# A change to a kernel

A Trainium2 kernel in raw Bass. Each change is traced through the code before it is run; then its result is given, and at the end why.

## The inputs

The reference program's inputs, by name, type and shape:

~~~text
L0_attn_x: float32 [1, 4096, 256]
L0_attn_W_in: float32 [4384, 256]
L0_attn_b_in: float32 [4384]
L0_attn_conv_w: float32 [2304, 4]
L0_attn_dt_bias: float32 [32]
L0_attn_A_log: float32 [32]
L0_attn_D: float32 [32]
L0_attn_norm_w: float32 [2048]
L0_attn_W_out: float32 [256, 2048]
L0_attn_b_out: float32 [256]
L0_ffn_w_gate: float32 [16, 256]
L0_ffn_w1_e: float32 [16, 128, 256]
L0_ffn_w3_e: float32 [16, 128, 256]
L0_ffn_w2_e: float32 [16, 256, 128]
L0_ffn_w1_s: float32 [256, 256]
L0_ffn_w3_s: float32 [256, 256]
L0_ffn_w2_s: float32 [256, 256]
L1_attn_Wq: float32 [256, 256]
L1_attn_gq: float32 [256]
L1_attn_bq: float32 [256]
L1_attn_Wk: float32 [256, 256]
L1_attn_gk: float32 [256]
L1_attn_bk: float32 [256]
L1_attn_Wv: float32 [256, 256]
L1_attn_gv: float32 [256]
L1_attn_bv: float32 [256]
L1_attn_Wp: float32 [256, 256]
L1_attn_bp: float32 [256]
L1_ffn_Wg: float32 [8, 256]
L1_ffn_W1: float32 [8, 512, 256]
L1_ffn_W2: float32 [8, 512, 256]
L1_ffn_W3: float32 [8, 256, 512]
~~~

## The kernel

This version passes the check below. Parts that the changes do not touch are left out, as marked.

~~~python
import numpy as np
import concourse.bass as bass
from concourse import mybir
from contextlib import ExitStack
F32 = mybir.dt.float32
I32 = mybir.dt.int32
ALU = mybir.AluOpType
ACT = mybir.ActivationFunctionType
AX = mybir.AxisListType
ds = bass.ds
P = 128
S, D = 4096, 256
# ... lines 13 to 18 left out
H, HP, N = 32, 64, 128
INTER = H * HP
CH = INTER // P
CC = CH + 2
TAPS = 4
TB = 2
BLK = TB * P
NB = S // BLK
NQ = 4
HQ = H // NQ
CQ = CH // NQ
GW = HQ * HP
STEPS = TB * NQ
# ... lines 32 to 35 left out
E0, K0, F0, GR0, TG0 = 16, 4, 128, 4, 2
# ... lines 37 to 56 left out
    def inside(self, total):
        return 0 <= self.n < total
# ... lines 59 to 62 left out
def pipeline(total, drain, body):
    for n in range(total + drain):
        body(Step(n))
def reached(eng, sem, step, ring=0, per=1):
    at = step.back(ring)
    if at.n >= 0:
        eng.wait_ge(sem, at.n * per + per)
def landed(eng, sems, step, ring=0):
    at = step.back(ring)
# ... lines 72 to 75 left out
        self.eng, self.sem, self.count = eng, sem, 0
# ... lines 77 to 80 left out
def bcast(ap, n):
    return ap.unsqueeze(2).to_broadcast([ap.shape[0], ap.shape[1], n])
def middle(ap, n):
    return ap.unsqueeze(1).to_broadcast([ap.shape[0], n, ap.shape[1]])
# ... lines 85 to 107 left out
def constants(nc, top, sem):
    sb = lambda n, s, d=F32: top.enter_context(nc.sbuf_tensor(n, s, d))
    k = {
        "ident": sb("ident", [P, P]),
        "upto": sb("upto", [P, P]),
        "before": sb("before", [P, P]),
# ... lines 114 to 116 left out
    with nc.Block() as block:
        @block.gpsimd
        def _(pool):
            nc.gpsimd.memset(k["ident"][:], 0.0).then_inc(zeroed, 1)
            nc.gpsimd.memset(k["upto"][:], 1.0).then_inc(zeroed, 1)
# ... lines 122 to 130 left out
class Shared:
    def __init__(self, nc, ctx, sem, xnT, w13s, w2s, sh_dram):
        sb = lambda n, s, d=F32: ctx.enter_context(nc.sbuf_tensor("f_" + n, s, d))
# ... lines 134 to 141 left out
    def up(self, pe, j):
        g, c = divmod(j, 2)
        for bank, off, done, kept in ((self.h1, 0, self.s_up1, self.s_silu), (self.h3, FS, self.s_up3, self.s_kept)):
            if j:
                pe.wait_ge(kept, j)
# ... lines 147 to 187 left out
def norm_phase(nc, sem, tag, k, xs, x_dram, xnT, rows, w_small, small, ns, loads, blank, xn, s_row, bias_dt, u, z, s_weights):
    ctx = ExitStack()
    sb = lambda n, s, d=F32: ctx.enter_context(nc.sbuf_tensor(tag + n, s, d))
    ps = lambda n: ctx.enter_context(nc.psum_tensor(tag + n, [P, GT], F32))
    with ctx:
# ... lines 193 to 204 left out
        with nc.Block() as block:
            @block.sync
            def _(sp):
# ... lines 208 to 211 left out
                def step(s):
# ... lines 213 to 218 left out
            def _(dve):
# ... lines 220 to 234 left out
                def invert(part):
                    at = slice(part * T // PARTS, (part + 1) * T // PARTS)
# ... lines 237 to 240 left out
                def step(s):
# ... lines 242 to 254 left out
                    if q.inside(NG):
                        reached(dve, s_q, q)
                        nc.vector.tensor_copy(small[:, ds(q.n * BIG, BIG), :],
                                              q_ps[:].rearrange("p (t c) -> p t c", t=BIG)[:, :, 0:ns]).then_inc(s_qc, 1)
                pipeline(NG, LATE, step)
            @block.gpsimd
            def _(pool):
# ... lines 262 to 265 left out
                for g in range(NG):
                    at = slice(g * BIG, (g + 1) * BIG)
                    pool.wait_ge(s_qc, g + 1)
                    link(v.tensor_tensor(u[:, at, :], small[:, at, E0:SM0], middle(bias_dt[:, 0, :], BIG), ALU.add))
# ... lines 270 to 272 left out
            def _(act):
                def root(part):
                    at = slice(part * T // PARTS, (part + 1) * T // PARTS)
                    act.wait_ge(s_small, 7 * part + 7)
                    nc.scalar.activation(tmp[:, at], var[:, at], ACT.Sqrt).then_inc(s_std, 1)
                def step(s):
# ... lines 279 to 281 left out
                    if g.inside(NG):
                        reached(act, s_t, g)
                        for c in range(KD):
                            ins = nc.scalar.activation(xnT[:, c, ds(g.n * GT, GT)], t_ps[c][:], ACT.Copy)
# ... lines 286 to 294 left out
                pipeline(NG, 2, step)
            @block.tensor
            def _(pe):
                def step(s):
# ... lines 299 to 307 left out
                    if p.inside(NG):
                        reached(pe, s_pc, p, 1)
                        reached(pe, s_tc, p)
                        for c in range(KD):
                            ins = nc.tensor.matmul(p_ps[:], w_small[:, c, :], xnT[:, c, ds(p.n * GT, GT)],
# ... lines 313 to 322 left out
                pipeline(NG, 3, step)
def ranks(nc, link, dst, src, n, buf):
    v = nc.vector
    for e in range(n):
        one = src[:, :, e:e + 1]
        if e + 1 < n:
            ins = v.tensor_tensor(buf[:, :, e + 1:, e], one.to_broadcast([P, T, n - 1 - e]), src[:, :, e + 1:], ALU.is_ge)
        if e:
            ins = v.tensor_tensor(buf[:, :, :e, e], one.to_broadcast([P, T, e]), src[:, :, :e], ALU.is_gt)
    link(ins)
    link(v.tensor_reduce(dst, buf[:], AX.X, ALU.add))
def route_phase(nc, sem, k, small, posi, pay, etab_i, decay, s_blank, s_row, shared):
    ctx = ExitStack()
    e_n, k_n, nt = E0, K0, NT0
    M = E0 // GR0
    C8 = TG0 * M
    sb = lambda n, s, d=F32: ctx.enter_context(nc.sbuf_tensor("r0_" + n, s, d))
    ps = lambda n: ctx.enter_context(nc.psum_tensor("r0_" + n, [P, GT], F32))
    with ctx, Semaphores(nc, sem) as own:
        sc, sel, wgt, rank, pos, tmp, incl = (sb(n, [P, T, e_n]) for n in ("sc", "sel", "wgt", "rank", "pos", "rtmp", "incl"))
        cmp = sb("cmp", [P, T, C8, C8])
        gs, grank, pair, allowed, cum = (sb(n, [P, T, GR0]) for n in ("gs", "grank", "pair", "gsel", "gcum"))
# ... lines 345 to 347 left out
        row = sb("row", [P, T])
# ... lines 349 to 362 left out
        with nc.Block() as block:
# ... lines 364 to 371 left out
                    nc.tensor.matmul(within[:, 0:W], k["before"][:], flat, start=True, stop=True)
# ... lines 373 to 388 left out
            def _(dve):
# ... lines 390 to 392 left out
                extra["middle"](dve)
                s4 = sc[:].rearrange("p t (g m) -> p t g m", m=M)
                link(v.tensor_tensor(gs[:], s4[:, :, :, 0], s4[:, :, :, 1], ALU.add))
                for a, b in ((0, 2), (0, 3), (1, 2), (1, 3), (2, 3)):
                    link(v.tensor_tensor(pair[:], s4[:, :, :, a], s4[:, :, :, b], ALU.add))
                    link(v.tensor_tensor(gs[:], gs[:], pair[:], ALU.max))
# ... lines 399 to 414 left out
                for j, dst in enumerate((r4, w4)):
# ... lines 416 to 423 left out
                link(v.tensor_reduce(row[:], wgt[:], AX.X, ALU.add))
                link(v.tensor_scalar(row[:], row[:], 1e-6, None, ALU.add))
                link(v.reciprocal(row[:], row[:]))
                link(v.tensor_tensor(wgt[:], wgt[:], bcast(row[:], e_n), ALU.mult))
# ... lines 428 to 441 left out
                link(v.scalar_tensor_tensor(pos[:], middle(base[:], T), float(P), pos[:], ALU.mult, ALU.add))
# ... lines 443 to 450 left out
                link(v.tensor_tensor(ecmp[:], middle(endt[:], JC), bcast(jf[:], e_n), ALU.is_le))
                link(v.tensor_reduce(ef[:], ecmp[:], AX.X, ALU.add))
                link(v.tensor_scalar(etab_i[:], ef[:], float(e_n - 1), None, ALU.min))
def decay_work(nc, ctx, sem, k, small, u, z, a_log, dt, tabs, acum_dram, eacum_dram, w_out, norm_col, s_sh, big,
               within, totals, side):
    sb = lambda n, s, d=F32: ctx.enter_context(nc.sbuf_tensor(n, s, d))
    ps = lambda n: ctx.enter_context(nc.psum_tensor(n, [P, GT], F32))
    e = sb("dt_e", [P, T, H])
    z2 = small[:].rearrange("p t c -> p (t c)")[:, 0:T * H].rearrange("p (t h) -> p t h", h=H)
    acc = e
    ea = sb("exp_a", [P, H])
# ... lines 462 to 466 left out
    s_e, s_adt, s_sum, s_sumk, s_rows, s_rowc, s_exp, s_st, s_k, s_rec, s_rowe = (sem("dt_" + n) for n in (
        "exp", "adt", "sums", "sums_kept", "rows", "rows_kept", "exps", "stored", "diff", "reciprocal", "rows_exped"))
    s_far = sem("dt_far_set")
    s_big = [sem(f"big_weights{n}") for n in range(len(big))]
    cols = T * H // 2
# ... lines 472 to 478 left out
    def middle_of_vector(dve):
# ... lines 480 to 493 left out
        link(v.scalar_tensor_tensor(u[:], dt[:], -1.0, middle(ea[:], T), ALU.mult, ALU.mult))
        dve.sem_inc(s_adt, 1)
    def vector(dve):
        dve.wait_ge(s_sumk, 2)
        nc.vector.tensor_tensor(tabs[:, :, 1, :], tabs[:, :, 2, :], tabs[:, :, 0, :], ALU.add).then_inc(s_k, 1)
    def scalar(act, scores):
        a = nc.scalar.activation
        a(e[:], z[:], ACT.Exp).then_inc(s_e, 1)
        a(ea[:], a_log[:], ACT.Exp).then_inc(s_e, 1)
        scores()
        for j in range(UPS):
            if j == SUMS:
                for n in range(2):
                    act.wait_ge(s_sum, n + 1)
                    a(half(tabs[:, :, 0, :], n), sum_ps[:].rearrange("p (t h) -> p t h", h=H), ACT.Copy, scale=-1.0)
                    a(half(tabs[:, :, 2, :], n), tot_ps[:].rearrange("p (t h) -> p t h", h=H), ACT.Copy).then_inc(s_sumk, 1)
# ... lines 510 to 512 left out
                a(rowsE, rowsT, ACT.Exp).then_inc(s_rowe, 1)
# ... lines 514 to 516 left out
            if j == COUNT - 1:
                act.wait_ge(s_big[0], 16)
                for c in range(CH):
                    a(w_out[:, c, :], w_out[:, c, :], ACT.Copy, scale=norm_col[:, c:c + 1])
        side.keep_down(act, UPS // 2 - 1)
        act.wait_ge(s_k, 1)
        a(tabs[:, :, 1:3, :].rearrange("p t a h -> p t (a h)"),
          tabs[:, :, 1:3, :].rearrange("p t a h -> p t (a h)"), ACT.Exp).then_inc(s_exp, 1)
    def tensor(pe, count):
        flat = u[:].rearrange("p t h -> p (t h)")
        pe.wait_ge(s_sh, 48)
        for j in range(UPS):
            if j == SUMS:
                pe.wait_ge(s_adt, 1)
                for n in range(2):
                    if n:
                        pe.wait_ge(s_sumk, n)
                    nc.tensor.matmul(sum_ps[:], k["upto"][:], flat[:, n * cols:(n + 1) * cols], start=True, stop=True)
                    nc.tensor.matmul(tot_ps[:], k["ones"][:], flat[:, n * cols:(n + 1) * cols], start=True, stop=True).then_inc(s_sum, 1)
                    for g in range(BIG):
                        at = n * BIG + g
                        ins = nc.tensor.matmul(row_ps[n][:, g * P:(g + 1) * P], flat[:, at * P:(at + 1) * P], k["upto"][:],
                                               start=True, stop=True)
                    ins.then_inc(s_rows, 1)
            side.up(pe, j)
# ... lines 542 to 547 left out
    def sync(sp):
# ... lines 549 to 551 left out
        for b in range(1, VB):
            sp.dma_start(acum_dram.rearrange("t q b h l -> (t q) b h l")[:, b, :, 0:b * VW],
                         far[:, :, 0:b * VW].to_broadcast([P, HQ, b * VW])).then_inc(s_st, 16)
# ... lines 555 to 569 left out
    return {"gpsimd": gpsimd, "middle": middle_of_vector, "vector": vector, "scalar": scalar,
            "tensor": tensor, "sync": sync}
class Events:
    def __init__(self, sem, per, base=0):
        self.sem, self.per, self.base = sem, per, base
    def wait(self, eng, i, n):
# ... lines 576 to 588 stand in the diff
    sb = lambda n, s, d=F32: ctx.enter_context(nc.sbuf_tensor("m_" + n, s, d))
    OLD = TAPS - 1
    PW = BLK + OLD
    with ctx:
        cv = sb("cv", [P, 6, BLK])
        hT = sb("hT", [P, CC, BLK])
# ... lines 595 to 604 stand in the diff
        hdd = sb("hdd", [P, 2, GW])
        state = sb("state", [P, INTER])
        sq = sb("sq", [P, 2, CQ, P])
        sqacc = sb("sqacc", [P, TB, CQ, P])
        sqf = sb("sqf", [P, TB, P])
        bsum, wsum = sb("bsum", [P, CC]), sb("wsum", [P, OLD, CC])
        early = sb("early", [P, OLD, CC])
        mo = sb("mo", [P, TB, D])
        xrow = sb("xrow", [P, TB, K0, RW])
        bank = lambda n: ctx.enter_context(nc.psum_tensor("m_" + n, [P, GT], F32))
        hp, gp, up, tr, out_ps = [bank("hp0"), bank("hp1")], bank("gp"), bank("up"), bank("tr"), bank("out")
# ... lines 616 to 619 left out
        hproj, heva, tapped = ev("h_projected", CC), ev("h_kept", CC), ev("tapped", CC * OLD)
        silued = ev("silued", CC // 2)
        gproj, gkept = ev("g_projected", CH), ev("g_kept", CH)
        turned, turn_kept = ev("turned", CC), ev("turn_kept", CC)
        ta_done, tb_done, c_copied = ev("sums_copied", 1), ev("decays_copied", 1), ev("c_copied", 1)
        exped, mixed, scaled = ev("exped", STEPS), ev("mixed", STEPS), ev("c_scaled", STEPS)
        off, upd, diag = ev("off_done", STEPS), ev("update_done", STEPS), ev("diag_done", STEPS)
        y3d, gated = ev("y3_done", STEPS), ev("gated", STEPS)
        grown, hddd, aged = ev("state_grown", STEPS), ev("hdd_done", STEPS), ev("state_aged", STEPS)
        squared, summed = ev("squared", STEPS), ev("squares_summed", STEPS - TB)
        outd, mok = ev("out_done", STEPS), ev("mo_kept", 1)
        ss_done, ss_kept, folded = ev("ss_done", 1), ev("ss_kept", 1), ev("squares_folded", 2 * TB)
        s_ar = [sem(f"m_rows_loaded{n}") for n in range(4)]
        s_er = [sem(f"m_decay_rows_loaded{n}") for n in range(TB)]
# ... lines 634 to 638 left out
        rows_e = eacum_dram.rearrange("t h l -> t (h l)")
        def fresh(q):
            first = [0, 1] if q == 0 else []
            own = [conv_of(q * CQ + c) for c in range(CQ)]
            soon = first + own[:2]
            return soon + [None] * (4 - len(soon)), own[2:]
        with nc.Block() as block:
            @block.sync
            def _(sp):
                def token_rows(i, t):
                    if i:
                        sp.wait_ge(s_scat[t], i * (K0 * 16))
                    row = tokens(rows, i * TB + t)
                    sp.dma_start(xrow[:, t, :, 0:D], row.to_broadcast([P, K0, D])).then_inc(s_row[t], 16)
                    sp.dma_start(xrow[:, t, :, D:RW].bitcast(I32), pay[:, i * TB + t]).then_inc(s_row[t], 16)
                def row_matrix(n):
                    if n >= NB * STEPS:
                        return
                    i, s = divmod(n, STEPS)
                    q, t = divmod(s, TB)
                    diag.wait(sp, i, s - 3)
                    for b in range(VB):
# ... lines 661 to 668 stand in the diff
                        token_rows(0, 0)
                    if q == 1:
                        token_rows(i, 1)
                    if q == NQ - 1 and i + 1 < NB:
                        token_rows(i + 1, 0)
                    if i == 0 and q == 0:
                        row_matrix(0)
                        row_matrix(1)
                        sp.dma_start(etab_dram.rearrange("(c p) -> p c", p=P), etab_i[:], allow_slow_non_contiguous=True).then_inc(s_et, 16)
# ... lines 678 to 690 stand in the diff
                sp.wait_ge(s_mo, NB * 16 + 16)
            @block.gpsimd
            def _(pool):
                g = nc.gpsimd
                g.memset(state[:], 0.0).then_inc(s_init, 1)
                pool.wait_ge(s_init, 1)
                def scale(i, q, t):
                    s = q * TB + t
                    pool.wait_ge(s_er[t], (i * NQ + q) * 16 + 16)
                    c_copied.wait(pool, i, 1)
                    g.tensor_tensor(er[:, t], er[:, t], middle(cT[:, t * P:(t + 1) * P], HQ), ALU.mult).then_inc(scaled.sem, 1)
                def weigh(i, q, t):
                    s = q * TB + t
                    turn_kept.wait(pool, i, 2 + (q + 1) * CQ)
                    tb_done.wait(pool, i, 1)
# ... lines 706 to 718 stand in the diff
                        return
                    squared.wait(pool, i, s + 1)
                    summed.wait(pool, i, s - 3)
                    g.tensor_tensor(sqacc[:, t], sqacc[:, t], sq[:, s % 2], ALU.add).then_inc(summed.sem, 1)
                def fold_squares(i, t):
                    summed.wait(pool, i, STEPS - 2 * TB + t + 1)
                    half = sqacc[:, t, 0:CQ // 2]
                    g.tensor_tensor(half, half, sqacc[:, t, CQ // 2:CQ], ALU.add).then_inc(folded.sem, 1)
# ... lines 727 to 758 stand in the diff
            @block.scalar
            def _(act):
                a = nc.scalar.activation
                act.wait_ge(s_bias, 1)
                def first_tap(i, n):
                    c = chunk_of(n)
                    hproj.wait(act, i, n + 1)
                    silued.wait(act, i, n // 2 - 2)
                    a(cv[:, n % 6, :], hp[n % 2][:, OLD:PW], ACT.Identity, bias=bsum[:, c:c + 1],
                      scale=conv[:, c, OLD:TAPS]).then_inc(heva.sem, 1)
                def silu(i, q, pair):
                    n = pair * 2
                    tapped.wait(act, i, (n + 2) * OLD)
                    if pair:
                        y3d.wait(act, i, (q + 1) * TB - STEPS)
                    else:
                        turned.wait(act, i, 2 - CC)
                        c_copied.wait(act, i, 0)
                    a(hT[:, n:n + 2, :], cv[:, n % 6:n % 6 + 2, :], ACT.Silu).then_inc(silued.sem, 1)
                def gate(i, q, c):
                    gproj.wait(act, i, q * CQ + c + 1)
                    outd.wait(act, i, (q - 1) * TB)
                    squared.wait(act, i, (q - 1) * TB)
                    cc = q * CQ + c
                    a(gT[:, q % 2 * CQ + c, :], gp[:, 0:BLK], ACT.Silu, bias=bias[:, cc:cc + 1]).then_inc(gkept.sem, 1)
                def square(i, q, t):
                    s = q * TB + t
                    gated.wait(act, i, s + 1)
                    src = gT[:, q % 2 * CQ:(q % 2 + 1) * CQ, t * P:(t + 1) * P]
                    if q:
# ... lines 789 to 795 stand in the diff
                    if heads[0] == 0:
                        act.wait_ge(s_ar[s % 4], (i * 2 + s // 4 + 1) * 16 * VB)
# ... lines 798 to 808 stand in the diff
                        silu(*u, u[1] * 2 + 1)
                    for c in range(CQ):
                        if u:
                            gate(*u, c)
                            if c == 0:
# ... lines 814 to 837 stand in the diff
            @block.vector
            def _(dve):
                v_ = nc.vector
                link = Chain(dve, s_dve)
                b, w_ = bias[:, CH:CH + CC], lambda j: conv[:, :, j]
                link(v_.tensor_tensor(wsum[:, 0, :], w_(0), w_(1), ALU.add))
                link(v_.tensor_tensor(wsum[:, 1, :], wsum[:, 0, :], w_(2), ALU.add))
                link(v_.tensor_tensor(wsum[:, 2, :], wsum[:, 1, :], w_(3), ALU.add))
                link(v_.tensor_tensor(early[:, 0, :], b, wsum[:, 1, :], ALU.mult))
                link(v_.tensor_tensor(early[:, 1, :], b, wsum[:, 0, :], ALU.mult))
                link(v_.tensor_tensor(early[:, 2, :], b, w_(0), ALU.mult))
                link(v_.tensor_tensor(bsum[:], b, wsum[:, 2, :], ALU.mult))
                dve.sem_inc(s_bias, 1)
                def taps(i, n):
# ... lines 852 to 854 left out
                    if i == 0:
                        fix = v_.tensor_tensor(o[:, 0:OLD], o[:, 0:OLD], early[:, :, c], ALU.subtract)
                        link(fix)
                    for j in range(OLD):
                        if j:
                            tapped.wait(dve, i, n * OLD + j)
                        v_.scalar_tensor_tensor(o, hp[n % 2][:, j:j + BLK], conv[:, c, j:j + 1], o,
                                                ALU.mult, ALU.add).then_inc(tapped.sem, 1)
                def mix(i, q, t):
# ... lines 864 to 870 stand in the diff
                    turned.wait(dve, i, cc + 3)
                    diag.wait(dve, i, (q - 1) * TB)
                    hddd.wait(dve, i, (q - 1) * TB)
                    v_.tensor_tensor(hdt[:, q % 2, :, c * P:(c + 1) * P].rearrange("p t (h d) -> p t h d", d=HP),
                                     tr[:, 0:BLK].rearrange("p (t h d) -> p t h d", t=TB, d=HP),
                                     dt[:, ds(i * TB, TB), 2 * cc:2 * cc + 2].unsqueeze(3)
                                     .to_broadcast([P, TB, 2, HP]), ALU.mult).then_inc(turn_kept.sem, 1)
                def grow(i, q, t):
                    s = q * TB + t
                    upd.wait(dve, i, s + 1)
                    aged.wait(dve, i, s + 1)
                    cols = slice(q * GW, (q + 1) * GW)
                    v_.tensor_tensor(state[:, cols], state[:, cols], up[:], ALU.add).then_inc(grown.sem, 1)
                def finish(i, q, t):
                    s = q * TB + t
                    diag.wait(dve, i, s + 1)
                    gated.wait(dve, i, s)
                    for c in range(CQ):
                        cc, cols = q * CQ + c, slice(c * P, (c + 1) * P)
                        ins = v_.scalar_tensor_tensor(y1[:, cols], hT[:, conv_of(cc), t * P:(t + 1) * P],
                                                      d_col[:, cc:cc + 1], yt[s % 2][:, cols], ALU.mult, ALU.add)
                    ins.then_inc(y3d.sem, 1)
                    y3d.wait(dve, i, s + 1)
# ... lines 894 to 921 stand in the diff
                        if soon[c] is not None:
# ... lines 923 to 936 stand in the diff
                mm = nc.tensor.matmul
                def project(i, n):
                    tapped.wait(pe, i, (n - 1) * OLD)
                    col = (CH + chunk_of(n)) * P
                    for kd in range(KD):
                        ins = mm(hp[n % 2][:, 0:PW], w_proj[:, kd, col:col + P], xpad[:, kd, ds(i * BLK, PW)],
                                 start=kd == 0, stop=kd == KD - 1)
                    ins.then_inc(hproj.sem, 1)
                def project_gate(i, q, c):
                    cc = q * CQ + c
                    gkept.wait(pe, i, cc)
                    for kd in range(KD):
                        ins = mm(gp[:, 0:BLK], w_proj[:, kd, cc * P:(cc + 1) * P], xpad[:, kd, ds(i * BLK + OLD, BLK)],
                                 start=kd == 0, stop=kd == KD - 1)
                    ins.then_inc(gproj.sem, 1)
                def turn(i, n):
                    turn_kept.wait(pe, i, n)
                    silued.wait(pe, i, n // 2 + 1 if n >= 2 else 1)
                    for t in range(TB):
                        rows = slice(t * P, (t + 1) * P)
                        if n == 0:
                            ins = mm(tr[:, rows], hT[:, 0, rows], hT[:, 1, rows], start=True, stop=True)
                        else:
                            ins = nc.tensor.transpose(tr[:, rows], hT[:, 0 if n == 1 else n, rows], k["ident"][:])
                    ins.then_inc(turned.sem, 1)
# ... lines 962 to 968 stand in the diff
                        half = slice(h % 2 * HP, (h % 2 + 1) * HP)
                        ins = mm(yt[s % 2][half, c * P:(c + 1) * P], state[:, hc:hc + HP], er[:, t, h, :],
                                 start=h < 2, stop=False, skip_group_check=True)
                    ins.then_inc(off.sem, 1)
                def update(i, q, t):
# ... lines 974 to 980 stand in the diff
                    turn_kept.wait(pe, i, 2 + (q + 1) * CQ)
                    for h in range(HQ):
                        c = h // 2
                        half = slice(h % 2 * HP, (h % 2 + 1) * HP)
                        ins = mm(yt[s % 2][half, c * P:(c + 1) * P], hdt[:, q % 2, t, h * HP:(h + 1) * HP], ar[:, s % 4, h, :],
                                 start=False, stop=True, skip_group_check=True)
                    ins.then_inc(diag.sem, 1)
                def project_out(i, q, t):
                    s = q * TB + t
                    gated.wait(pe, i, s + 1)
                    if s == 0:
                        mok.wait(pe, i, 0)
                    for c in range(CQ):
                        cc = q * CQ + c
                        ins = mm(out_ps[:, t * D:(t + 1) * D], gT[:, q % 2 * CQ + c, t * P:(t + 1) * P], w_out[:, cc, :],
                                 start=s == 0 and c == 0, stop=cc == CH - 1, skip_group_check=True)
# ... lines 997 to 1009 stand in the diff
                        if u:
                            project_gate(*u, c)
                            if u[1] == 0 and c == 0:
# ... lines 1013 to 1040 stand in the diff
        self.up, self.down, self.nu, self.nd, self.up_at, self.down_at = up, down, nu, nd, up_at, down_at
    def load(self, q, e, s):
        q.dma_start(self.up_at(e), self.up[:, :, e * self.nu:(e + 1) * self.nu]).then_inc(s, 16)
        q.dma_start(self.down_at(e, 0, self.nd), self.down[:, e * self.nd:(e + 1) * self.nd]).then_inc(s, 16)
def sorted_phase(nc, sem, tag, k, by_slot, etab, experts, e_n, f, nt, y_dram, s_yg, beside):
    ctx = ExitStack()
    sb = lambda n, s, d=F32: ctx.enter_context(nc.sbuf_tensor(tag + n, s, d))
    ps = lambda n, w=GT: ctx.enter_context(nc.psum_tensor(tag + n, [P, w], F32))
    FC = f // P
    with ctx:
# ... lines 1051 to 1072 left out
        with nc.Block() as block:
# ... lines 1074 to 1113 left out
            def _(act):
# ... lines 1115 to 1119 left out
                def step(s):
# ... lines 1121 to 1132 left out
                pipeline(nt, 3, step)
            @block.vector
            def _(dve):
                v = nc.vector
                def step(s):
# ... lines 1138 to 1156 left out
                pipeline(nt, 3, step)
            @block.tensor
            def _(pe):
                held = {}
                def expert(s):
                    if s.n not in held:
                        held[s.n] = pe.value_load(etab[0:1, ds(s.n, 1)], min_val=0, max_val=e_n - 1)
                    return held[s.n]
                def step(s):
# ... lines 1166 to 1199 left out
                pipeline(nt, 3, step)
def turned_phase(nc, sem, tag, k, rows, lists, etab, experts, e_n, f, nt, y_dram, xnT, s_first, ahead):
    ctx = ExitStack()
    sb = lambda n, s, d=F32: ctx.enter_context(nc.sbuf_tensor(tag + n, s, d))
# ... lines 1204 to 1206 left out
    with ctx:
# ... lines 1208 to 1226 left out
        def reader(eng):
            numbers = {}
            def number(s):
                if s.inside(nt) and s.n not in numbers:
                    numbers[s.n] = eng.value_load(etab[0:1, ds(s.n, 1)], min_val=0, max_val=e_n - 1)
                return numbers.get(s.n)
            return number
        with nc.Block() as block:
# ... lines 1235 to 1264 left out
            def _(act):
                number = reader(act)
                def step(s):
# ... lines 1268 to 1279 left out
                    if c.inside(nt) and c.n % 2 == 0:
                        reached(act, s_dn, c)
                        landed(act, s_y, c, YR)
                        nc.scalar.activation(y[:, c.slot(YR), :], d_ps[0][:, 0:D], ACT.Copy, scale=gate_of(c.n)).then_inc(s_yk[0], 1)
                pipeline(nt, 3, step)
            @block.vector
            def _(dve):
                v = nc.vector
                number = reader(dve)
                def step(s):
# ... lines 1290 to 1309 left out
                pipeline(nt, 3, step)
            @block.tensor
            def _(pe):
                number = reader(pe)
                def step(s):
# ... lines 1315 to 1344 left out
                pipeline(nt, 3, step)
class Join:
    def __init__(self, nc, ctx, sem, xs, x_dram, mo_dram, sh_dram, ss, b_out, w_small, loads, s_w1, room, yg):
        sb = lambda n, s, d=F32: ctx.enter_context(nc.sbuf_tensor("j_" + n, s, d))
# ... lines 1349 to 1357 left out
    def sync(self, sp):
        for g in range(NG):
# ... lines 1360 to 1366 left out
            for dst, src in list(zip(at, self.drams))[0:3 if g < SHARED_EARLY else 2]:
                sp.dma_start(dst, tokens(src, g * BIG, BIG)).then_inc(self.s_in[g % 2], 16)
# ... lines 1369 to 1380 left out
    def add_bias(self, pool, n):
        g, rest = divmod(n - self.FIRST + 4, 11)
# ... lines 1383 to 1385 left out
        self.nc.gpsimd.tensor_tensor(self.sr[:, g % 2], self.sr[:, g % 2], middle(self.b_out[:], BIG), ALU.add).then_inc(self.s_b, 1)
    def tile(self, dve, n):
        g, at = divmod(n - self.FIRST, 11)
# ... lines 1389 to 1410 left out
def bridge_phase(nc, sem, k, xs, y_dram, xnT, rows, w_small, w_qkv, w_p, bn_g, bn_b, bp, lists, etab, etab_dram, out, s_out, w13s, w2s, arena, s_yg, experts, ahead):
    ctx = ExitStack()
    sb = lambda n, s, d=F32: ctx.enter_context(nc.sbuf_tensor("b_" + n, s, d))
# ... lines 1414 to 1419 left out
    with ctx:
# ... lines 1421 to 1439 left out
        row = sb("row", [P, T])
# ... lines 1441 to 1457 left out
        bank = [ctx.enter_context(nc.psum_tensor(f"b_bank{n}", [P, GT], F32)) for n in range(8)]
# ... lines 1459 to 1498 left out
        with nc.Block() as block:
# ... lines 1500 to 1561 left out
            def _(pe):
                mm = nc.tensor.matmul
# ... lines 1564 to 1588 left out
                def step(s):
# ... lines 1590 to 1621 left out
                for n in AFTER[:18]:
                    if n == AFTER[4]:
# ... lines 1624 to 1626 left out
                        mm(totals[:, 0:W], k["ones"][:], flat, start=True, stop=True).then_inc(s_pre, 1)
# ... lines 1628 to 1673 left out
            def _(act):
# ... lines 1675 to 1682 left out
                def step(s):
# ... lines 1684 to 1711 left out
                for n in AFTER[:16]:
                    if n == AFTER[5]:
                        act.wait_ge(s_e, 1)
                        ac(wgt[:], rt[:], ACT.Exp).then_inc(s_ex, 1)
# ... lines 1716 to 1756 left out
            def _(dve):
# ... lines 1758 to 1778 left out
                def unit(n):
                    g, r = row_of(n)
                    dve.wait_ge(s_kept, n + 1)
                    v.bn_stats(stats[:, r, ds(g, 1), :].rearrange("p a s -> p (a s)"), plane(r, g)).then_inc(s_st, 1)
                def step(s):
# ... lines 1784 to 1871 left out
                def load(m):
# ... lines 1873 to 1886 left out
                    v.tensor_tensor(half(0), half(0), wide(bcast(token_f[:, at], k_n)), ALU.mult).then_inc(s_load, 1)
                def moments(a, b, upto):
                    dve.wait_ge(s_st, upto)
# ... lines 1890 to 1913 left out
                def add_bias(g):
                    part = xs[:, g * BIG:(g + 1) * BIG, :]
                    v.tensor_tensor(part, part, middle(bp[:], BIG), ALU.add).then_inc(s_bp, 1)
# ... lines 1917 to 1963 left out
def program(nc, x, w_proj, b_proj, b_dt, conv_w, dt_bias, a_log, d_col, norm_col, w_out, b_out,
# ... lines 1965 to 1972 left out
    row = lambda ap: ap.partition_broadcast(P)
    with ExitStack() as top:
        sem = lambda n: top.enter_context(nc.semaphore(n))
        sb0 = lambda ctx: (lambda n, s, d=F32: ctx.enter_context(nc.sbuf_tensor(n, s, d)))
        k = constants(nc, top, sem)
        sb = sb0(top)
# ... lines 1979 to 1988 left out
        with ExitStack() as ssd:
            sb = sb0(ssd)
            dt = sb("dt", [P, T, H])
            tabs = sb("tabs", [P, T, 3, H])
            wpj, wo = sb("wpj", [P, KD, (CH + CC) * P]), sb("wo", [P, CH, D])
            bias, conv, dcol, ncol = sb("bias", [P, CH + CC]), sb("conv", [P, CC, TAPS]), sb("dcol", [P, CH]), sb("ncol", [P, CH])
# ... lines 1995 to 2077 left out
def layout(i):
# ... lines 2079 to 2083 left out
    up = lambda w, v: np.concatenate([w, v], axis=1)
# ... lines 2085 to 2114 left out
~~~

## The check

Each version is built for the chip and then run in the instruction-level simulator with its race detector on. The run must end, and the outputs must be finite and agree with the reference within bounds. A version can fail by a data race, a semaphore race, a deadlock, NaN or inf, wrong values, a read of memory that it has not written, or a refusal by the build. The simulator fills memory that was never written with NaN and refuses most reads of bytes that still belong to an earlier tile.

## Change 1, to the kernel above

~~~diff
--- before.py
+++ after.py
@@ -576,13 +576,25 @@
         value = i * self.per + n + self.base
         if value > 0:
             eng.wait_ge(self.sem, value)
-DEPTH = 2
+DEPTH = 3
 def slots(body):
     for n in range(NB * NQ + DEPTH):
         def at(lag):
             i, q = divmod(n - lag, NQ)
             return (i, q) if 0 <= i < NB else None
-        body(at(0), at(1), at(2))
+        body(n, at(0), at(1))
+def older(m):
+    return divmod(m - 1, NQ) + (1,) if 0 < m <= NB * NQ else None
+def newer(m):
+    return divmod(m, NQ) + (0,) if 0 <= m < NB * NQ else None
+def pair(m):
+    return [s for s in (older(m), newer(m)) if s]
+def kept(i, t):
+    return 1 + i % 2 if t else 0
+def both(i):
+    return slice(0, 2 + i % 2, 1 + i % 2)
+def last_of(step):
+    return step is not None and step[1] == NQ - 1 and step[2] == TB - 1
 def ssd_phase(nc, sem, k, xpad, w_proj, w_out, bias, conv, d_col, dt, tabs, acum_dram, eacum_dram, ss, mo_dram,
               rows, posi, pay, by_slot, etab_i, etab_dram, etab):
     ctx = ExitStack()
@@ -595,10 +607,10 @@
         cT = sb("cT", [P, BLK])
         gT = sb("gT", [P, 2 * CQ, BLK])
         hdt = sb("hdt", [P, 2, TB, GW])
-        btok = sb("btok", [P, TB, N])
-        ta = sb("ta", [P, TB, H])
-        tb = sb("tb", [P, TB, 2, H])
-        gm = sb("gm", [P, TB, P])
+        btok = sb("btok", [P, TB + 1, N])
+        ta = sb("ta", [P, TB + 1, H])
+        tb = sb("tb", [P, TB + 1, 2, H])
+        gm = sb("gm", [P, TB + 1, P])
         ar = sb("ar", [P, 4, HQ, P])
         er = sb("er", [P, TB, HQ, P])
         y1 = sb("y1", [P, GW])
@@ -661,8 +673,16 @@
                         src = acum_dram[ds(i * TB + t, 1), q, b].rearrange("a h l -> (a h l)")
                         sp.dma_start(ar[b * VW:(b + 1) * VW, s % 4].rearrange("p h l -> p (h l)"),
                                      src.partition_broadcast(VW)).then_inc(s_ar[s % 4], 16)
-                def body(w, u, v):
+                def decay_rows(i, q, t):
+                    s = q * TB + t
+                    off.wait(sp, i, s - 1)
+                    src = rows_e[ds(i * TB + t, 1), q * HQ * P:(q + 1) * HQ * P]
+                    sp.dma_start(er[:, t].rearrange("p h l -> p (h l)"),
+                                 src.rearrange("a n -> (a n)").partition_broadcast(P)).then_inc(s_er[t], 16)
+                def body(n, w, u):
                     if not w:
+                        for i, q, t in pair(n):
+                            decay_rows(i, q, t)
                         return
                     i, q = w
                     if i == 0 and q == 0:
@@ -678,13 +698,9 @@
                     if i == 1 and q == 0:
                         sp.wait_ge(s_et, 16)
                         sp.dma_start(etab[:], etab_dram[0:NT0].unsqueeze(0)).then_inc(s_et, 16)
-                    for t in range(TB):
-                        s = q * TB + t
-                        off.wait(sp, i, s - 1)
-                        src = rows_e[ds(i * TB + t, 1), q * HQ * P:(q + 1) * HQ * P]
-                        sp.dma_start(er[:, t].rearrange("p h l -> p (h l)"),
-                                     src.rearrange("a n -> (a n)").partition_broadcast(P)).then_inc(s_er[t], 16)
-                        row_matrix(i * STEPS + s + TB)
+                    for i, q, t in pair(n):
+                        decay_rows(i, q, t)
+                        row_matrix(i * STEPS + q * TB + t + TB)
                 sp.sem_inc(s_mo, 16)
                 slots(body)
                 sp.wait_ge(s_et, 32)
@@ -706,13 +722,13 @@
                     upd.wait(pool, i, s - 1)
                     g.tensor_tensor(hdd[:, s % 2].rearrange("p (h c) -> p h c", c=HP),
                                     hdt[:, q % 2, t].rearrange("p (h c) -> p h c", c=HP),
-                                    bcast(tb[:, t, 0, q * HQ:(q + 1) * HQ], HP), ALU.mult).then_inc(hddd.sem, 1)
+                                    bcast(tb[:, kept(i, t), 0, q * HQ:(q + 1) * HQ], HP), ALU.mult).then_inc(hddd.sem, 1)
                 def age(i, q, t):
                     s = q * TB + t
                     off.wait(pool, i, s + 1)
-                    grown.wait(pool, i, s)
+                    grown.wait(pool, i, s if t else s + TB - STEPS)
                     sv = state[:, q * GW:(q + 1) * GW].rearrange("p (h c) -> p h c", c=HP)
-                    g.tensor_tensor(sv, sv, bcast(tb[:, t, 1, q * HQ:(q + 1) * HQ], HP), ALU.mult).then_inc(aged.sem, 1)
+                    g.tensor_tensor(sv, sv, bcast(tb[:, kept(i, t), 1, q * HQ:(q + 1) * HQ], HP), ALU.mult).then_inc(aged.sem, 1)
                 def add_squares(i, q, t):
                     s = q * TB + t
                     if q == 0:
@@ -727,32 +743,37 @@
                     folded.wait(pool, i, 2 * t + 1)
                     ss_done.wait(pool, i, 0)
                     g.tensor_tensor(sqf[:, t], sqacc[:, t, 0], sqacc[:, t, 1], ALU.add).then_inc(folded.sem, 1)
-                def body(w, u, v):
+                def body(n, w, u):
                     if w:
                         i, q = w
-                        for n in range(q * TB, q * TB + TB):
-                            t, r = divmod(n, K0)
+                        for m in range(q * TB, q * TB + TB):
+                            t, r = divmod(m, K0)
                             if r == 0:
                                 pool.wait_ge(s_row[t], i * 32 + 32)
                             pool.indirect_dma_start(by_slot, bass.IndirectOffsetOnAxis(posi[:, i * TB + t, r:r + 1], 0),
                                                     xrow[:, t, r, :], None).then_inc(s_scat[t], 16)
+                    a, b, last = older(n - 1), newer(n - 1), newer(n - 2)
+                    if b:
+                        mixed.wait(pool, b[0], b[1] * TB + 1)
+                        scale(*b)
+                    if last:
+                        add_squares(*last)
+                    if a:
+                        weigh(*a)
+                    if b:
+                        weigh(*b)
+                    if a:
+                        age(*a)
+                    if b:
+                        age(*b)
+                    if last and last[1] == NQ - 1:
+                        fold_squares(last[0], 0)
                     if u:
-                        i, q = u
-                        mixed.wait(pool, i, q * TB + TB)
-                        scale(i, q, 0)
-                        weigh(i, q, 0)
-                        weigh(i, q, 1)
-                        age(i, q, 0)
-                        scale(i, q, 1)
-                    if v:
-                        add_squares(*v, 1)
-                        if v[1] == NQ - 1:
-                            fold_squares(v[0], 1)
-                    if u:
-                        age(i, q, 1)
-                        add_squares(i, q, 0)
-                        if q == NQ - 1:
-                            fold_squares(i, 0)
+                        scale(*u, 1)
+                    if a:
+                        add_squares(*a)
+                        if last_of(a):
+                            fold_squares(a[0], 1)
                 slots(body)
                 for t in range(TB):
                     pool.wait_ge(s_scat[t], NB * K0 * 16)
@@ -789,7 +810,7 @@
                         summed.wait(act, i, s - 3)
                         a(sq[:, s % 2], src, ACT.Square).then_inc(squared.sem, 1)
                     else:
-                        folded.wait(act, i, 0)
+                        folded.wait(act, i, (t + 1 - TB) * 2)
                         a(sqacc[:, t], src, ACT.Square).then_inc(squared.sem, 1)
                 def exps(i, q, t, heads):
                     s = q * TB + t
@@ -798,11 +819,12 @@
                         ta_done.wait(act, i, 1)
                     for h in heads:
                         row = ar[:, s % 4, h, :]
-                        ins = a(row, row, ACT.Exp, bias=ta[:, t, q * HQ + h:q * HQ + h + 1])
+                        ins = a(row, row, ACT.Exp, bias=ta[:, kept(i, t), q * HQ + h:q * HQ + h + 1])
                     if heads[-1] == HQ - 1:
                         ins.then_inc(exped.sem, 1)
-                def body(w, u, v):
-                    soon, late = fresh(w[1]) if w else ([None] * 4, [])
+                def body(n, w, u):
+                    soon, late = fresh(w[1]) if w else ([None] * 4, [None] * 2)
+                    last = newer(n - 2)
                     if u:
                         if u[1] == 0:
                             silu(*u, 0)
@@ -814,24 +836,28 @@
                                 silu(*u, u[1] * 2 + 2)
                         if soon[c] is not None:
                             first_tap(w[0], soon[c])
-                        if c == 1 and v:
-                            square(*v, 1)
-                    for t, lead in enumerate((1, 2)):
-                        if w:
-                            exps(*w, t, range(0, lead))
-                            first_tap(w[0], late[t])
-                            exps(*w, t, range(lead, HQ))
-                    if v and v[1] == NQ - 1:
-                        i = v[0]
+                        if c == 1 and last:
+                            square(*last)
+                    for step, chunk in ((older(n), 0), (newer(n), 1)):
+                        lead = chunk + 1
+                        if step:
+                            exps(*step, range(0, lead))
+                        if late[chunk] is not None:
+                            first_tap(w[0], late[chunk])
+                        if step:
+                            exps(*step, range(lead, HQ))
+                    step = older(n - 1)
+                    if last_of(step):
+                        i = step[0]
                         outd.wait(act, i, STEPS)
                         act.wait_ge(s_mo, i * 16 + 16)
                         a(mo[:].rearrange("p t d -> p (t d)"), out_ps[:], ACT.Copy).then_inc(mok.sem, 1)
                         mok.wait(act, i, 1)
                         act.dma_start(tokens(mo_dram, i * TB, TB), mo[:]).then_inc(s_mo, 16)
-                    if u:
-                        square(*u, 0)
-                    if v and v[1] == NQ - 1:
-                        i = v[0]
+                    if step:
+                        square(*step)
+                    if last_of(older(n - 2)):
+                        i = older(n - 2)[0]
                         ss_done.wait(act, i, 1)
                         a(ss[:, ds(i * TB, TB)], tr[:, BLK:BLK + TB], ACT.Copy).then_inc(ss_kept.sem, 1)
                 slots(body)
@@ -864,7 +890,7 @@
                     s = q * TB + t
                     exped.wait(dve, i, s + 1)
                     turn_kept.wait(dve, i, 1)
-                    v_.scalar_tensor_tensor(ar[:, s % 4], ar[:, s % 4], 3.0e38, middle(gm[:, t, :], HQ),
+                    v_.scalar_tensor_tensor(ar[:, s % 4], ar[:, s % 4], 3.0e38, middle(gm[:, kept(i, t), :], HQ),
                                             ALU.min, ALU.mult).then_inc(mixed.sem, 1)
                 def keep(i, q, c):
                     cc = q * CQ + c
@@ -894,28 +920,31 @@
                     gkept.wait(dve, i, (q + 1) * CQ)
                     gg = gT[:, q % 2 * CQ:(q % 2 + 1) * CQ, t * P:(t + 1) * P]
                     v_.tensor_tensor(gg, gg, y1[:].rearrange("p (c l) -> p c l", l=P), ALU.mult).then_inc(gated.sem, 1)
-                def body(w, u, v):
-                    soon, late = fresh(w[1]) if w else ([None] * 4, [])
+                def body(n, w, u):
+                    soon, late = fresh(w[1]) if w else ([None] * 4, [None] * 2)
+                    a, b = older(n - 1), newer(n - 1)
                     if w and w[1] == 0:
-                        exped.wait(dve, w[0], 0)
-                        v_.tensor_copy(ta[:], tabs[:, ds(w[0] * TB, TB), 0, :]).then_inc(ta_done.sem, 1)
+                        i = w[0]
+                        exped.wait(dve, i - 1, 0)
+                        v_.tensor_copy(ta[:, both(i)], tabs[:, ds(i * TB, TB), 0, :]).then_inc(ta_done.sem, 1)
                     if u and u[1] == 0:
                         i = u[0]
                         silued.wait(dve, i, 1)
+                        hddd.wait(dve, i - 1, 0)
+                        aged.wait(dve, i - 1, 0)
+                        v_.tensor_copy(tb[:, both(i)], tabs[:, ds(i * TB, TB), 1:3, :]).then_inc(tb_done.sem, 1)
+                        src = tr[:, 0:BLK].rearrange("p (t c) -> p t c", t=TB)
+                        turned.wait(dve, i, 1)
+                        v_.tensor_tensor(gm[:, both(i)], src, middle(k["upto"][:], TB), ALU.mult).then_inc(turn_kept.sem, 1)
+                        turned.wait(dve, i, 2)
+                        upd.wait(dve, i - 1, 0)
+                        v_.tensor_copy(btok[:, both(i)], src).then_inc(turn_kept.sem, 1)
                         scaled.wait(dve, i, 0)
                         v_.tensor_copy(cT[:], hT[:, 1, :]).then_inc(c_copied.sem, 1)
-                        hddd.wait(dve, i, 0)
-                        aged.wait(dve, i, 0)
-                        v_.tensor_copy(tb[:], tabs[:, ds(i * TB, TB), 1:3, :]).then_inc(tb_done.sem, 1)
-                        src = tr[:, 0:BLK].rearrange("p (t c) -> p t c", t=TB)
-                        turned.wait(dve, i, 1)
-                        v_.tensor_tensor(gm[:], src, middle(k["upto"][:], TB), ALU.mult).then_inc(turn_kept.sem, 1)
-                        turned.wait(dve, i, 2)
-                        upd.wait(dve, i, 0)
-                        v_.tensor_copy(btok[:], src).then_inc(turn_kept.sem, 1)
-                    if u:
-                        mix(*u, 0)
-                        mix(*u, 1)
+                    if a:
+                        mix(*a)
+                    if b:
+                        mix(*b)
                     for c in range(CQ):
                         if u:
                             keep(*u, c)
@@ -923,14 +952,14 @@
                             taps(w[0], soon[c])
                     if w:
                         taps(w[0], late[0])
-                    if u:
-                        grow(*u, 0)
-                        finish(*u, 0)
+                    if a:
+                        finish(*a)
+                        grow(*a)
                     if w:
                         taps(w[0], late[1])
-                    if u:
-                        finish(*u, 1)
-                        grow(*u, 1)
+                    if b:
+                        finish(*b)
+                        grow(*b)
                 slots(body)
             @block.tensor
             def _(pe):
@@ -962,7 +991,7 @@
                 def from_state(i, q, t):
                     s = q * TB + t
                     scaled.wait(pe, i, s + 1)
-                    grown.wait(pe, i, s)
+                    grown.wait(pe, i, s if t else s + TB - STEPS)
                     y3d.wait(pe, i, s - 1)
                     for h in range(HQ):
                         hc, c = (q * HQ + h) * HP, h // 2
@@ -974,7 +1003,7 @@
                     s = q * TB + t
                     hddd.wait(pe, i, s + 1)
                     grown.wait(pe, i, s)
-                    mm(up[:], btok[:, t, :], hdd[:, s % 2], start=True, stop=True).then_inc(upd.sem, 1)
+                    mm(up[:], btok[:, kept(i, t), :], hdd[:, s % 2], start=True, stop=True).then_inc(upd.sem, 1)
                 def inside(i, q, t):
                     s = q * TB + t
                     mixed.wait(pe, i, s + 1)
@@ -997,13 +1026,14 @@
                     ins.then_inc(outd.sem, 1)
                 def add_up(i):
                     folded.wait(pe, i, 2 * TB)
-                    turn_kept.wait(pe, i + 1 if i + 1 < NB else i, 2 + CQ if i + 1 < NB else CC)
+                    turn_kept.wait(pe, i + 1 if i + 1 < NB else i, 2 + 2 * CQ if i + 1 < NB else CC)
                     ss_kept.wait(pe, i, 0)
                     for t in range(TB):
                         ins = mm(tr[:, BLK + t:BLK + t + 1], sqf[:, t, :], k["ones"][:, 0:1], start=True, stop=True)
                     ins.then_inc(ss_done.sem, 1)
-                def body(w, u, v):
-                    soon, late = fresh(w[1]) if w else ([None] * 4, [])
+                def body(n, w, u):
+                    soon, late = fresh(w[1]) if w else ([None] * 4, [None] * 2)
+                    a, b, last = older(n - 1), newer(n - 1), newer(n - 2)
                     if u and u[1] == 0:
                         turn(u[0], 0)
                     for c in range(CQ):
@@ -1013,28 +1043,27 @@
                                 turn(u[0], 1)
                         if soon[c] is not None:
                             project(w[0], soon[c])
+                        if c == 2 and last:
+                            project_out(*last)
                         if u:
-                            if u[1] == 1 and c == 0:
+                            if u[1] == 2 and c == 0:
                                 ss_kept.wait(pe, u[0], 0)
                             turn(u[0], 2 + u[1] * CQ + c)
                     if w:
                         project(w[0], late[0])
-                    if u:
-                        from_state(*u, 0)
-                        inside(*u, 0)
-                        update(*u, 0)
+                    for step in pair(n - 1):
+                        from_state(*step)
+                        inside(*step)
+                    if a:
+                        update(*a)
                     if w:
                         project(w[0], late[1])
-                    if v:
-                        project_out(*v, 1)
-                    if u:
-                        from_state(*u, 1)
-                        inside(*u, 1)
-                        update(*u, 1)
-                    if v and v[1] == NQ - 1:
-                        add_up(v[0])
-                    if u:
-                        project_out(*u, 0)
+                    if a:
+                        project_out(*a)
+                    if b:
+                        update(*b)
+                    if last_of(older(n - 2)):
+                        add_up(older(n - 2)[0])
                 slots(body)
 class Experts:
     def __init__(self, up, down, nu, nd, up_at, down_at):
~~~

### Trace

1. Diff in order.
- `DEPTH = 3`; `body(n, at(0), at(1))`. `older(m)` is step t=1 of group m-1, `newer(m)` is step t=0 of group m.
- `kept(i,t)`: slot 0 for t=0, slot 1+i%2 for t=1. `both(i)`: slots {0,1} for even i, {0,2} for odd i.
- `btok`, `ta`, `tb`, `gm` grow to three slots.
- Sync: `decay_rows` split off, issued by `pair(n)`, also when w is empty.
- Pool: `weigh` and `age` index by `kept`; `age` at t=0 waits on an older `grown`; body reordered.
- Scalar: `folded` wait changed, `exps` bias slot, squares and the `ss` copy moved.
- Vector: waits before the `ta`, `tb`, `btok` copies move back a block; `cT` copy moved; a/b order.
- Tensor: `from_state` grown wait, `update` slot, `project_out` and `add_up` positions.

2. Does the step order stay sequential? `pair(0)` gives (0,0,0), s=0. `pair(1)` gives (0,0,1) and (0,1,0), s=1, 2. `pair(4)` gives (0,3,1) and (1,0,0), s=7 then s=0 of the next block. With NB=16, `pair(64)` gives only (15,3,1). So every STEPS-counted semaphore still advances in s order. The final slot is n=66, where `older(64)` reaches `add_up(15)`.

3. Growth: btok 256 B, ta 128 B, tb 256 B, gm 512 B, in all 1152 B per partition. The total cannot be formed from the printed lines. The strided slice `slice(0,3,2)` is a plain free-dimension step on VectorE and has two entries, matching the [P,TB,...] sources.

4. `tb` slot 0: written by VectorE in slot n=4i+1 for block i, with `hddd.wait(dve, i-1, 0)`, value 8(i-1). The last readers are `weigh` and `age` of (i-1,3,0), s=6. Is s=6 covered? In VectorE's slot 4i, b is `newer(4i-1)`, s=6, and `grow(*b)` waits `upd` and `aged` to 8(i-1)+7. `update` s=6 waited `hddd` s+1. Both pool reads are thus complete. Slot 1+i%2 was last read by block i-2, which the 8(i-1) values cover.

5. `btok` slot 0: last read by `update` s=6, and the same `upd` wait in `grow` orders it. `gm` slot 0: read by `mix` s=6 on VectorE; `finish` s=6 waits `diag` s+1, which followed `mixed` s+1. Ordered, through a semaphore and not merely by the queue.

6. `ta` is written one group earlier, in slot n=4i when `w[1] == 0`: `exped.wait(dve, i - 1, 0)` then `tensor_copy(ta[:, both(i)], ...)`. For i=1, n=4: the value is 0, so `if value > 0` issues no wait at all. `both(1)` writes slots 0 and 2. Which reader of slot 0 is latest? ScalarE's `exps` for `newer(3)` = (0,3,0), s=6, with `kept(0,0)`=0. Here the writer runs in slot 4, only one slot after that reader. Does earlier VectorE work cover it?

7. VectorE slot 3: a is `older(2)` = (0,1,1), s=3; b is `newer(2)` = (0,2,0), s=4. `mix(*b)` waits `exped` 5 only. `exped` 7 is the increment of s=6. `mix` of s=6 comes in slot 4, after the `ta` copy. So the `exped` semaphore does not cover the reader.

8. Indirect edges. ScalarE slot 3 ends in this order: exps s=5 around `first_tap(late[0])`; for chunk 1, `lead`=2: `exps(*step, range(0, 2))`, `first_tap(w[0], late[1])`, `exps(*step, range(2, 8))`; then `square` of s=3. VectorE's `taps(w[0], late[1])` can order heads 0 and 1, through heva. Heads 2 to 7 are issued after that increment.

9. Could VectorE's last calls in slot 3, `finish(*b)` and `grow(*b)`, s=4, bring an edge from those later heads?
- `finish` waits `diag` 5, `gated` 4 and `gkept` 12. The twelfth `gkept` is a gate of u=(0,2), earlier in ScalarE's slot 3.
- `grow` waits `upd` 5 and `aged` 5. `update` s=4 waits `hddd` 5. PE before it ran `project_out` s=3 (`gated` 4) and `project(late[1])` (`tapped`).
- Pool `age` s=4 follows `add_squares(*last)`, s=2, whose `squared` 3 comes from the c==1 point of ScalarE's slot 3. `add_squares(*a)`, which needs the square after the exps, stands after `age(*b)`.
- Sync's row loads feed ScalarE and Pool and return nothing from the s=6 exps.
None of these edges starts after heads 2 to 7. Lines 852 to 854 of `taps` are left out and cannot be read; what follows rests on the printed waits.

10. Bytes: head h reads `ta[:, 0, 24+h]` for q=3, HQ=8, so heads 2 to 7 read columns 26 to 31 of slot 0. The copy for block 1 writes all 32 columns of slot 0. Two engines, a read and a write, with no semaphore between them. The same holds for i=2 (value 8, against the needed 15) and every later block. The removed `exped.wait(dve, w[0], 0)` demanded 8i, which covered s=6. Per the Trainium skill's architecture page, engines run in parallel and only a semaphore orders them, so ScalarE being usually ahead closes nothing. If it lagged, the exponent bias would come from the next block; usually the numbers would still be right.

11. PSUM and circular waits, briefly. The `cT` copy now follows `turned` 2, and it waits `scaled` 8i, whose last increment is `scale(*u, 1)` of (i-1,3) in pool slot 4i. That needs only `c_copied` of block i-1, so no cycle. `gate` waits `outd` (q-1)·2, supplied by `project_out(*a)` one slot earlier. `keep` waits `diag` and `hddd` (q-1)·2, also from the previous slot.

12. `grown` at t=0 becomes s+TB-STEPS = 2q-6, that is count 8(i-1)+2q+2: it includes (i-1,q,1), the last writer of these q columns of `state`. At t=1 it includes (i,q,0). `update` retains `grown` s for `up`. The column sets are disjoint between adjacent groups, so the relaxation holds.

13. `add_up(i)` runs in slot 4(i+1)+2 and waits `turn_kept` 2+8 of block i+1, which u=(i+1,1) has just produced transposes for; VectorE's keeps in that slot do not depend on it. `mo`: ScalarE copies in slot 4(i+1)+1 after `outd` 8, and PE's next s=0 `project_out` comes in slot 4(i+1)+2 behind `mok`. The square at t=1 waits `folded` 4i, as is needed before overwriting `sqacc`.

14. Forecast: the sequential order, the shared `tb`, `gm`, `btok` slots and the waits for progress hold. The slot shared by t=0 of all blocks is not protected for `ta`: the copy in VectorE slot 4 is unordered with ScalarE's exps of s=6, heads 2 to 7. This missing edge exists on every schedule and should be reported as a data race at the first block boundary; wrong values would need an unfavourable timing and rank behind it.

Verdict before the run: it fails with a data race (chance of passing: 10 in 100).

### Result

The version failed with a data race.

~~~text
RaceCondition: Single-core race (core 0)
WRITE(m_ta) without proper synchronization with prior op READ(m_ta) which is Activation instruction #183, but this WRITE is only synchronized with Activation instructions through #182.
Prior Instruction I-4602 : ACT Activation out=[dt.float32@m_ar_set+2304:[[4096, 128], [1, 128]]] in=[dt.float32@m_ar_set+2304:[[4096, 128], [1, 128]], dt.float32@m_ta_set+26:[[96, 128], [1, 1]], 1, 0] func=ActivationFunctionType.Exp 
Current Instruction I-8789 : DVE TensorCopy out=[dt.float32@m_ta_set:[[96, 128], [64, 2], [1, 32]]] in=[dt.float32@tabs_set+192:[[3072, 128], [96, 2], [1, 32]]]  update:S[m_sums_copied]++1
~~~

## Trying a fix

Steps 6 to 10 found it. Prior READ `m_ta_set+26`, `m_ar_set+2304` is s=6, head 2; the current WRITE, from `tabs_set+192` with stride 64, is block 1's copy into slots 0 and 2. The copy must await `exped` 8i-1; 8i would demand s=7 too.

~~~diff
--- before.py
+++ after.py
@@ -926,5 +926,5 @@
                     if w and w[1] == 0:
                         i = w[0]
-                        exped.wait(dve, i - 1, 0)
+                        exped.wait(dve, i, -1)
                         v_.tensor_copy(ta[:, both(i)], tabs[:, ds(i * TB, TB), 0, :]).then_inc(ta_done.sem, 1)
                     if u and u[1] == 0:
~~~

Count 8i-1 is the increment on head 7 of s=6, so every reader of slot 0 precedes the copy; block 0 still skips the wait. ScalarE reaches s=6 in slot 4i-1, needing VectorE only through that slot, so no cycle appears. The other slot was last read by block i-2, which the count also covers. No space is added; a second, hidden race remains the main risk. Chance of passing: 85 in 100.

The patched version passed the check.

The run confirms that `exped` at 8i-1 closes the reported race and that the check meets no second one; the patched version was not run on a chip. It cures the fault. The `ta` copy now waits for the last s=6 exponential; the three-slot layout and step order stay. "The copy must await `exped` 8i-1" is too strong: `squared` at 8(i-1)+4, issued after those exponentials, would also order it.

## Why change 1 failed

The deciding rule is that a refill must be ordered after the slot's last reader; it comes from the code and the message. Before the change, `exped.wait(dve, w[0], 0)` with 8i protected the copy. A chip would be exposed too: the Trainium skill's architecture page says engines run in parallel and unsynchronised access to the same memory is a real hazard. No run here shows corrupted output.

The trace in hindsight. The forecast was right. Steps 6 to 10 decided it.

Step 3 is false: "btok 256 B" and "in all 1152 B". One `btok` slot is N=128 fp32, 512 B, so the growth is 512+128+256+512 = 1408 B per partition. The verdict does not depend on it. Step 11's "needs only `c_copied`" is too narrow: `scale` also waits `s_er[t]`, whose load waits `off`, and it stands behind the pool's earlier calls of slot 4i. None of these needs the `cT` copy of block i, so "no cycle" stands.

Step 8's edge through `first_tap(late[1])` rests on the left-out opening of `taps`, as step 9 says of those lines; the message's last covered Activation instruction fits it. Step 10's "usually the numbers would still be right" is a guess that no run shows.

The patched version leaves the `hddd`, `aged` and `upd` waits before the `tb` and `btok` copies as they were and passes, which agrees with steps 4 and 5.

To carry over. When a change splits a buffer into a slot shared by every block and a slot alternating by block, and moves the refill's wait back a block, compute the wait value at i=1 and compare it with the count of the shared slot's last reader, for each copy separately; where the value falls short, look for another wait that already orders that reader.
